# A change to a kernel

A Trainium2 kernel in raw Bass. Each change is traced through the code before it is run; then its result is given, and at the end why.

## The inputs

From the reference program:

~~~python
kernel_name = 'mk_perceiver_d1_seqx_r4_dd0b7d'
~~~

The reference program's inputs, by name, type and shape:

~~~text
x: float32 [16, 64, 256]
ctx_1024: float32 [16, 1601, 256]
L0_xattn_Wq: float32 [256, 512]
L0_xattn_Wk: float32 [256, 512]
L0_xattn_Wv: float32 [256, 512]
L0_xattn_Wo: float32 [512, 256]
L0_xattn_bo: float32 [256]
L0_attn_Wq: float32 [256, 256]
L0_attn_bq: float32 [256]
L0_attn_Wk: float32 [256, 256]
L0_attn_bk: float32 [256]
L0_attn_Wv: float32 [256, 256]
L0_attn_bv: float32 [256]
L0_attn_Wo: float32 [256, 256]
L0_attn_bo: float32 [256]
L0_ffn_w_gate: float32 [1024, 256]
L0_ffn_w_up: float32 [1024, 256]
L0_ffn_w_down: float32 [256, 1024]
~~~

## The kernel

This version passes the check below. Parts that the changes do not touch are left out, as marked.

~~~python
from contextlib import ExitStack
import concourse.bass as bass
from concourse import mybir
F32 = mybir.dt.float32
F32R = mybir.dt.float32r
BF16 = mybir.dt.bfloat16
ACT = mybir.ActivationFunctionType
ALU = mybir.AluOpType
AX = mybir.AxisListType
P = 128
BANK = 512
ROUND = 1.5 * 2.0 ** 23
MASKED = -1e30
def perceiver_layer(nc, a, out):
    NB, S, D = a["x"].shape
# ... lines 16 to 20 left out
    KD = D // P
    NJ = NH // 2
# ... lines 23 to 43 left out
    with ExitStack() as ctx:
# ... lines 45 to 48 left out
        ps = [ctx.enter_context(nc.psum_tensor(f"bank{i}", [P, BANK], F32)) for i in range(8)]
# ... lines 50 to 71 left out
        prob = sb("prob", [P, 2, NJ, M])
# ... lines 73 to 89 left out
        PW = 2 * P
        up8 = sb("up8", [P, KD * F], BF16)
        w_q8 = [heads[:, :, 0:PW].bitcast(BF16), up8[:, :].rearrange("p (n c) -> p n c", n=NJ),
                heads[:, :, PW:2 * PW].bitcast(BF16)]
# ... lines 94 to 110 left out
        WO1, (AQ, AK, AV, AO) = parts_at(0, NJ), (parts_at(NJ * D + i * KD * D, KD) for i in range(4))
        both = prob[:, :, :, :].rearrange("p t j m -> p t (j m)")
        x_a = both[:, :, 0:D]
        q_sb = both[:, 0, D:D + KD * PW].rearrange("p (t o r) -> p t o r", t=2, o=KD)
        k_sb = both[:, 1, D:D + KD * PW].rearrange("p (t o r) -> p t o r", t=2, o=KD)
        at = D + KD * PW
# ... lines 117 to 121 left out
        x_f = both[:, :, at:at + D]
# ... lines 123 to 127 left out
        xn_a = both[:, :, at:at + D]
        xq8 = both[:, :, at:at + D].bitcast(BF16)
        xq, xqT = xq8[:, :, 0:D], xq8[:, :, D:2 * D]
# ... lines 131 to 135 left out
        h_in = pair_parts(0, NJ, PW)
        xT = pair_parts(NJ * PW, KD, PW)
        oT = pair_parts((NJ + KD) * PW, KD, PW)
        raw_n_f = raw_n[:, :, :, :].rearrange("p a t d -> p (a t d)")
        VC = 4 * AD + 2
# ... lines 141 to 143 left out
        bo2_bc = raw_n_f[:, at:at + D]
        hq8 = sq_raw.bitcast(BF16)
        hq, hqT = hq8[:, :, 0:F], hq8[:, :, F:2 * F]
        a_ps, f_ps = ps[0:4], ps[4:8]
# ... lines 148 to 200 left out
        T = {name: sem("t_" + name) for name in (
            "heads_hi", "heads_lo", "y1", "x1", "stats1", "mv1", "var1", "rstd1", "xn1", "xt", "xt_hi", "xt_lo",
            "k_ps", "q_ps", "v_ps", "k_sb", "q_sb", "k_act", "k_dve", "v_sb", "score", "smax", "shifted", "exp",
            "turned", "turned_out", "pv", "rinv", "o", "ot", "ot_hi", "ot_lo", "y2", "bias",
            "x2", "kept", "stats2", "mv2", "var2", "rstd2", "xn2", "amax", "aclip", "ainv", "ascale",
            "xround", "xq", "xqt", "xqt_out", "gate", "up", "relu", "relu2", "hid", "hmax", "a2", "c", "hraw", "habs",
# ... lines 207 to 221 left out
        wclip_ok = sem("wclip_ok")
        wround_ok = sem("wround_ok")
        wq8_ok = sem("wq8_ok")
        hidk_ok = sem("hidk_ok")
        bo_ok = sem("bo_ok")
        def is_last(p):
            return isinstance(p, int) and p == RT // 2 - 1
# ... lines 229 to 231 left out
        def starts(b):
            return isinstance(b, int) and b == 0
# ... lines 234 to 243 left out
        def _(sp):
# ... lines 245 to 314 left out
            sp.dma_start(bo2_bc, a["aBo"].partition_broadcast(P)).then_inc(ld_bo2, 16)
# ... lines 316 to 322 left out
        def _(pool):
# ... lines 324 to 344 left out
            def batch(b, pair, zero, more_t):
                split_n(b, 1)
                split_n(b, 2)
                if zero:
                    pool.wait_ge(ot_ok, pair * 2)
                    for tile in (acc_hi, acc_lo):
                        half = nhalf[:, 0:1].unsqueeze(2).broadcast_to([P, KD, NQ])
# ... lines 352 to 380 left out
            pool.tensor_tensor(xs[:, :, :], xs[:, :, :], bo_bc.unsqueeze(1).broadcast_to([P, RT, D]),
                               ALU.add).then_inc(bo_ok, 1)
# ... lines 383 to 389 left out
            batch(NB - 2, PAIRS - 1, False, False)
            def split_square(n, slot_):
                pool.wait_ge(sq_hi_ok, n + 1)
                pool.tensor_tensor(ct_lo_f[:, n * 4 * D:(n + 1) * 4 * D], sq_raw[:, slot_, :],
                                   ct_hi_f[:, n * 4 * D:(n + 1) * 4 * D].bitcast(F32), ALU.subtract
                                   ).then_inc(sq_lo_ok, 1)
            split_square(0, 0)
            split_n(NB - 1, 1)
            split_square(1, 1)
            split_n(NB - 1, 2)
            split_n(NB - 1, 3)
            pool.wait_ge(n_lo_ok, NB * NG)
            pool.memset(raw_n_f[:, 0:2 * FT * VC], 0.0).then_inc(zero_v, 1)
            pool.wait_ge(zero_v, 1)
            for h in range(2):
                pool.memset(v_blk[h * S:(h + 1) * S, :, :, 4 * AD + h:4 * AD + h + 1], 1.0).then_inc(zero_v, 1)
            pool.wait_ge(zero_v, 3)
            split_square(2, 0)
            pool.wait_ge(ld_bo2, 16)
            def rstd_of(n, stage, p):
                pool.wait_ge(T["var" + stage], p + 1)
                pool.tensor_tensor(rstd_p[:, n, :], var_p[:, n, :], nhalf[:, 0:2], ALU.pow).then_inc(T["rstd" + stage], 1)
            def keep_x(p):
# ... lines 413 to 425 stand in the diff
            keep_x(RT // 2 - 1)
        @block.scalar
        def _(act):
            def split_t(b, c, scored):
                lo, hi = CH[c]
                if scored:
                    act.wait_ge(score_ok, b * NS + (NS // 2 + 2 * (c + 1) - NS))
                act.wait_ge(ld_t[c % 2], (b * 2 + (c // 2 + 1)) * 16)
                act.activation(ct_hi[:, :, lo:hi], raw_t[:, c % 2, :, 0:hi - lo], ACT.Copy).then_inc(t_hi_ok, 1)
            def split_n(b, g, read):
                lo, hi = GR[g]
                n = cols(hi - 1)
                if read:
                    act.wait_ge(pv_ok, b * NT + (hi - NT))
                act.wait_ge(ld_n[g % 2], (b * 2 + (g // 2 + 1)) * 16)
                act.activation(cn_hi[0:n, lo:hi, :], raw_n[0:n, g % 2, 0:hi - lo, :], ACT.Copy).then_inc(n_hi_ok, 1)
            def exps(b, par, j):
                act.wait_ge(nmax_ok, b * 2 + (j // 2 + 1))
                act.activation(prob[:, par, j, :], prob[:, par, j, :], ACT.Exp, bias=nmax[:, par, j:j + 1],
                               scale=1.0, accum_out=rsum[:, par, j:j + 1]).then_inc(exp_ok, 1)
            def split_qp(pair, g):
                m, k = g // KD, g % KD
                act.wait_ge(qp_ok, pair * NG_Q + (g + 1))
                act.activation(qp_hi[:, :, k, 2 * m * P:2 * (m + 1) * P].rearrange("p b (j r) -> p j b r", j=2),
                               pair_ps[g % 2], ACT.Copy).then_inc(qp_hi_ok, 1)
            def split_acc(b, par):
                act.wait_ge(pv_ok, b * NT + NT)
                for k in range(KD):
                    act.activation(acc_hi[:, par, k, :], acc_ps[par][k][:, :], ACT.Copy).then_inc(acc_hi_ok, 1)
            def split_p(b, par, t):
                s, n = slot(par, t), cols(t)
                act.wait_ge(turn_ok, b * NT + (t + 1))
                act.activation(pt_hi[0:n, s, :], turn_ps[s][0:n, :], ACT.Copy).then_inc(pt_hi_ok, 1)
            def heads_in(p):
                act.activation(h_in[0], heads[:, :, bass.ds(p * PW, PW)], ACT.Copy).then_inc(T["heads_hi"], 1)
            def split_square(n, slot_):
                act.wait_ge(ld_sq[n], 16 if n == 0 else 32)
                act.activation(ct_hi_f[:, n * 4 * D:(n + 1) * 4 * D], sq_raw[:, slot_, :], ACT.Copy).then_inc(sq_hi_ok, 1)
# ... lines 464 to 489 left out
            def take_rows(h):
                for r in range(h * RT // 2, (h + 1) * RT // 2):
                    act.wait_ge(xt_ok, r + 1)
                    act.activation(xnT[:, :, r * P:(r + 1) * P],
                                   turn_ps[r % 2][:, 0:D].rearrange("p (k q) -> p k q", k=KD), ACT.Copy
# ... lines 495 to 498 left out
            def take_q(h, js):
                for j in js:
                    act.wait_ge(q_ok, h * NJ + j + 1)
                    act.activation(heads[:, j, h * BANK:(h + 1) * BANK], misc_ps[j % 2][:, :], ACT.Copy).then_inc(q_out, 1)
# ... lines 503 to 514 left out
            take_q(1, (0, 1))
            exps(0, 0, 3)
            take_q(1, (2, 3))
            split_p(0, 0, 0)
            split_t(1, 2, True)
            split_t(1, 3, True)
            batch(0, 0, 0, True, True)
            with act.Fori(0, PAIRS - 2) as i:
                batch(i * 2 + 1, 1, i, False, True)
                batch(i * 2 + 2, 0, i + 1, True, True)
            batch(NB - 3, 1, PAIRS - 2, False, True)
            batch(NB - 2, 0, PAIRS - 1, False, False)
            split_square(0, 0)
            split_square(1, 1)
            batch(NB - 1, 1, PAIRS - 1, False, False, False)
            split_acc(NB - 1, 1)
            def round_weights(n):
                act.wait_ge(wscale_ok, 1)
                act.activation(w_raw[n], w_raw[n], ACT.Copy, bias=ROUND, scale=w_scale[:, n:n + 1]).then_inc(wround_ok, 1)
            round_weights(0)
            round_weights(1)
            act.wait_ge(ld_b, 48)
            act.activation(bias_q[:, :], bias_qkv[:, 0, :], ACT.Copy, scale=AD ** -0.5).then_inc(biasq_ok, 1)
# ... lines 538 to 544 stand in the diff
                    act.wait_ge(T[name + "_ps"], p + 1)
                    for o in range(KD):
                        act.activation(o_sb_[:, :, o, :], a_ps[bank][:, o * PW:(o + 1) * PW].rearrange("p (t r) -> p t r", t=2),
                                       ACT.Identity, bias=bias[:, o:o + 1], scale=scale).then_inc(T[name + "_sb"], 1)
                    if name == "k":
                        act.wait_ge(T["k_sb"], p * 2 + 2)
# ... lines 551 to 561 stand in the diff
                    for o in range(2):
                        act.activation(relu[:, t, o * BANK:(o + 1) * BANK], f_ps[2 * t + o][:, :], ACT.Relu
                                       ).then_inc(T["relu"], 1)
            def square_gate(p):
                for t in range(2):
                    act.wait_ge(T["relu"], p * 4 + (2 * t + 2))
                    act.activation(relu[:, t, :], relu[:, t, :], ACT.Square).then_inc(T["relu2"], 1)
            def exp_turn(p):
                for t in range(2):
                    act.wait_ge(T["shifted"], p * 4 + (2 * t + 2))
                    act.activation(soft[:, t, :, :], soft[:, t, :, :], ACT.Exp).then_inc(T["exp"], 1)
                for t in range(2):
                    act.wait_ge(T["turned"], p * 2 + (t + 1))
                    for o in range(2):
                        act.activation(pT[:, t, 4 * o:4 * o + 4, :],
                                       a_ps[2 * t + o][:, :].rearrange("p (g r) -> p g r", g=4), ACT.Copy
                                       ).then_inc(T["turned_out"], 1)
            def round_hidden(p):
                act.wait_ge(T["hscale"], p + 1)
                for t in range(2):
                    act.activation(hid[:, t, :], hid[:, t, :], ACT.Copy, bias=ROUND, scale=hscale[:, t:t + 1]
                                   ).then_inc(T["hround"], 1)
# ... lines 584 to 590 stand in the diff
                    act.wait_ge(T["ht"], p * 2 + (t + 1))
                    act.activation(hqT[:, t, :], f_ps[2 * t][:, :].bitcast(BF16), ACT.Copy).then_inc(T["ht_out"], 1)
            def step(pa, pf):
                if pa is not None:
                    split_x(pa)
# ... lines 596 to 603 stand in the diff
                    take_gate(pf)
                    square_gate(pf)
                if pa is not None:
                    exp_turn(pa)
                if pf is not None:
                    round_hidden(pf)
                if pa is not None:
                    split_o(pa)
                if pf is not None:
                    take_hq(pf)
            step(0, None)
            with act.Fori(0, RT // 2 - 2) as i:
                step(i + 1, i)
            step(RT // 2 - 1, RT // 2 - 2)
            step(None, RT // 2 - 1)
        @block.vector
        def _(dve):
            def take_scores(b, par, n):
                j, c = group(n)
                lo, hi = CH[c]
                dve.wait_ge(score_ok, b * NS + (n + 1))
                dve.tensor_scalar(prob[:, par, j, lo:hi], score_ps[n % 2][:, 0:hi - lo], SCALE, None,
                                  ALU.mult, ALU.max, accum_out=cmax[:, par, j, c:c + 1]).then_inc(score_out, 1)
# ... lines 627 to 630 left out
            def normalise(b, par, j):
# ... lines 632 to 634 left out
                dve.tensor_scalar(prob[:, par, j, :], prob[:, par, j, :], rinv[:, par, j:j + 1], None,
                                  ALU.mult).then_inc(prob_ok, 1)
# ... lines 637 to 641 left out
            def place_q(pair, m):
# ... lines 643 to 650 left out
                for n, q, hi, lo in parts:
                    dve.tensor_scalar(hi, q, 1.0, None, ALU.mult).then_inc(qs_hi_ok, 1)
# ... lines 653 to 666 left out
            def take_heads(pair):
                for m in range(2):
                    dve.wait_ge(ot_ok, pair * 2 + (m + 1))
                    for h in range(2):
                        rows = slice(h * DH, (h + 1) * DH)
                        dve.tensor_scalar(heads[rows, 2 * m:2 * m + 2, bass.ds(pair * 2 * S, 2 * S)]
                                          .rearrange("p j (b q) -> p j b q", b=2),
                                          pair_ps[m][rows, :, :, h * S:(h + 1) * S], 1.0, None,
                                          ALU.mult).then_inc(heads_ok, 1)
            def heads_in(p):
                src = heads[:, :, bass.ds(p * PW, PW)]
                dve.wait_ge(T["heads_hi"], p + 1)
                dve.tensor_tensor(h_in[1], src, h_in[0].bitcast(F32), ALU.subtract).then_inc(T["heads_lo"], 1)
            def batch(b, par, pair, fold, after, more_n=True):
                for t in range(NT):
# ... lines 682 to 704 left out
                    else:
                        if t == 6:
                            heads_in(0)
                        if t in (2, 4, 8):
                            n = t // 3
                            dve.wait_ge(ld_f[n], 16)
                            dve.tensor_reduce(w_abs[:, n:n + 1], w_raw[n], AX.X, ALU.add, apply_absolute_value=True
                                              ).then_inc(wabs_ok, 1)
                        if t == 11:
                            dve.wait_ge(wsum_ok, 1)
                            dve.tensor_scalar(w_mean[:, :], score_ps[1][:, 0:3], 1.0 / (D * F), QEPS, ALU.mult, ALU.max
# ... lines 716 to 719 left out
            for h in range(2):
# ... lines 721 to 728 left out
                dve.tensor_scalar(veps[:, h * HR:(h + 1) * HR], mv[:, h * HR:(h + 1) * HR, 1], EPS, None, ALU.add
                                  ).then_inc(ln_v, 1)
            for h in range(2):
                dve.wait_ge(ln_p, h + 1)
                for r in range(h * HR, (h + 1) * HR):
                    dve.tensor_scalar(xn(r), xs[:, r, :], mv[:, r, 0:1], rstd[:, r:r + 1],
                                      ALU.subtract, ALU.mult).then_inc(xn_ok, 1)
# ... lines 736 to 762 left out
                batch(i * 2 + 2, 0, i + 1, True, True)
            batch(NB - 3, 1, PAIRS - 2, False, False)
            batch(NB - 2, 0, PAIRS - 1, False, True)
            batch(NB - 1, 1, PAIRS - 1, False, False, False)
            split_acc(NB - 1, 1)
            def weights_q(n):
                dve.wait_ge(wround_ok, n + 1)
                dve.tensor_scalar(w_q8[n], w_raw[n].rearrange("p (n c) -> p n c", n=NJ), ROUND - 1.0, ROUND, ALU.max, ALU.subtract).then_inc(wclip_ok, 1)
                dve.wait_ge(wclip_ok, n + 1)
                dve.tensor_scalar(w_q8[n], w_q8[n], 1.0, None, ALU.min).then_inc(wq8_ok, 1)
            def statistics(n, stage, p, x):
                for t in range(2):
                    dve.wait_ge(T["x" + stage], p * 2 + (t + 1))
                    dve.bn_stats(stats_p[:, n, t, :], x[:, t, :]).then_inc(T["stats" + stage], 1)
                for t in range(2):
                    dve.wait_ge(T["stats" + stage], p * 2 + (t + 1))
                    dve.memset(spare[:, n * 2 + t:n * 2 + t + 1], 0.0)
                    dve.bn_aggr(mv_p[:, n, t, :], stats_p[:, n, t, :]).then_inc(T["mv" + stage], 1)
                dve.wait_ge(T["mv" + stage], p * 2 + 2)
                dve.tensor_scalar(var_p[:, n, :], mv_p[:, n, :, 1], EPS, None, ALU.add).then_inc(T["var" + stage], 1)
            def normalise_rows(n, stage, p, x, xn_):
                dve.wait_ge(T["rstd" + stage], p + 1)
                for t in range(2):
# ... lines 786 to 798 stand in the diff
                for h in range(ACT_HEADS, HO):
                    dve.tensor_scalar(k_blk[:, :, :, h, :], keys, own[:, h:h + 1], None, ALU.mult).then_inc(T["k_dve"], 1)
                for t in range(2):
                    dve.wait_ge(T["v_ps"], p * 2 + (t + 1))
                    for b in range(2):
                        for h in range(2):
                            dve.tensor_scalar(
                                v_blk[h * S:(h + 1) * S, t, :, (2 * b + h) * AD:(2 * b + h + 1) * AD],
                                a_ps[2 * t + 1][b * S:(b + 1) * S, 0:D].rearrange("p (g h d) -> p g h d", h=2, d=AD)[:, :, h, :],
                                1.0, None, ALU.mult).then_inc(T["v_sb"], 1)
            def take_scores_a(p):
                for t in range(2):
                    dve.wait_ge(T["score"], p * 2 + (t + 1))
                    for o in range(2):
                        dve.tensor_reduce(nmax_a[:, t, o * HO:(o + 1) * HO],
                                          a_ps[2 * t + o][:, :].rearrange("p (h k) -> p h k", h=HO),
                                          AX.X, ALU.max, negate=True).then_inc(T["smax"], 1)
                    for o in range(2):
                        dve.wait_ge(T["smax"], p * 4 + (2 * t + o + 1))
                        dve.tensor_tensor(soft[:, t, o * HO:(o + 1) * HO, :],
                                          a_ps[2 * t + o][:, :].rearrange("p (h k) -> p h k", h=HO),
                                          nmax_a[:, t, o * HO:(o + 1) * HO].unsqueeze(2).broadcast_to([P, HO, S]),
                                          ALU.add).then_inc(T["shifted"], 1)
            def take_outputs(p):
                for t in range(2):
                    dve.wait_ge(T["pv"], p * 2 + (t + 1))
                    for o in range(2):
                        sums = a_ps[2 * t + o][:, 0:4 * VC].rearrange("p (g c) -> p g c", c=VC)
                        dve.reciprocal(rinv_a[:, t, o * HO:(o + 1) * HO].rearrange("p (g h) -> p g h", h=2),
                                       sums[:, :, 4 * AD:VC]).then_inc(T["rinv"], 1)
                    for o in range(2):
                        dve.wait_ge(T["rinv"], p * 4 + (2 * t + o + 1))
                        for b in range(2):
                            rows = slice(b * S, (b + 1) * S)
                            sums = a_ps[2 * t + o][rows, 0:4 * VC].rearrange("p (g c) -> p g c", c=VC)
                            dve.tensor_tensor(
                                o_sb[rows, t, o * P:(o + 1) * P].rearrange("p (g h d) -> p g h d", h=2, d=AD),
                                sums[:, :, 2 * b * AD:2 * (b + 1) * AD].rearrange("p g (h d) -> p g h d", h=2),
                                rinv_a[rows, t, o * HO:(o + 1) * HO].rearrange("p (g h) -> p g h", h=2).unsqueeze(3)
                                .broadcast_to([S, 4, 2, AD]), ALU.mult).then_inc(T["o"], 1)
# ... lines 839 to 852 stand in the diff
                    dve.tensor_reduce(amax[:, t:t + 1], xn_f[:, t, :], AX.X, ALU.max, apply_absolute_value=True
                                      ).then_inc(T["amax"], 1)
                dve.wait_ge(T["amax"], p * 2 + 2)
                dve.tensor_scalar(aclip[:, :], amax[:, :], QEPS, None, ALU.max).then_inc(T["aclip"], 1)
                dve.wait_ge(T["aclip"], p + 1)
                dve.reciprocal(ainv[:, :], aclip[:, :]).then_inc(T["ainv"], 1)
                dve.wait_ge(T["ainv"], p + 1)
                dve.tensor_scalar(ascale[:, :], ainv[:, :], QMAX, None, ALU.mult).then_inc(T["ascale"], 1)
                dve.wait_ge(T["ascale"], p + 1)
                for t in range(2):
                    dve.tensor_scalar(xn_f[:, t, :], xn_f[:, t, :], ascale[:, t:t + 1], ROUND, ALU.mult, ALU.add
                                      ).then_inc(T["xround"], 1)
                for t in range(2):
                    dve.wait_ge(T["xround"], p * 2 + (t + 1))
                    dve.tensor_scalar(xq[:, t, :], xn_f[:, t, :], ROUND, None, ALU.subtract).then_inc(T["xq"], 1)
            def scale_of_hidden(p):
                dve.tensor_tensor(a2[:, :], aclip[:, :], aclip[:, :], ALU.mult).then_inc(T["a2"], 1)
                dve.wait_ge(T["a2"], p + 1)
                dve.scalar_tensor_tensor(out=c_h[:, :], in0=a2[:, :], scalar=hid_k[:, 1:2], in1=aclip[:, :],
                                         op0=ALU.mult, op1=ALU.mult).then_inc(T["c"], 1)
            def hidden(p):
                for t in range(2):
                    dve.wait_ge(T["relu2"], p * 2 + (t + 1))
                    dve.wait_ge(T["up"], p * 2 + (t + 1))
                    for o in range(2):
                        here = slice(o * BANK, (o + 1) * BANK)
                        dve.tensor_tensor(hid[:, t, here], f_ps[2 * t + o][:, :], relu[:, t, here], ALU.mult
                                          ).then_inc(T["hid"], 1)
                for t in range(2):
# ... lines 882 to 887 stand in the diff
                dve.wait_ge(T["hraw"], p + 1)
                dve.tensor_scalar(habs[:, :], hraw[:, :], QEPS, None, ALU.max).then_inc(T["habs"], 1)
                dve.wait_ge(T["habs"], p + 1)
                dve.reciprocal(hinv[:, :], habs[:, :]).then_inc(T["hinv"], 1)
                dve.wait_ge(T["hinv"], p + 1)
                dve.scalar_tensor_tensor(out=hscale[:, :], in0=hinv[:, :], scalar=QMAX, in1=c_h[:, :],
                                         op0=ALU.mult, op1=ALU.mult).then_inc(T["hscale"], 1)
                dve.tensor_scalar(out_k[:, :], habs[:, :], hid_k[:, 2:3], None, ALU.mult).then_inc(T["out_k"], 1)
            def quantise_hidden(p):
                for t in range(2):
                    dve.wait_ge(T["hround"], p * 2 + (t + 1))
                    dve.tensor_scalar(hq[:, t, :], hid[:, t, :], ROUND, None, ALU.subtract).then_inc(T["hq"], 1)
            def add_ffn(p):
                dve.wait_ge(T["out_k"], p + 1)
                dve.wait_ge(T["kept"], p + 1)
                for t in range(2):
                    dve.wait_ge(T["y3"], p * 2 + (t + 1))
# ... lines 905 to 914 stand in the diff
                if pa is not None:
                    split_x(pa)
                if pf is not None:
# ... lines 918 to 923 stand in the diff
                    dve.wait_ge(T["heads_lo"], 2)
                    weights_q(2)
                if pf is not None:
                    scale_of_hidden(pf)
                if pa is not None:
                    take_scores_a(pa)
                if pf is not None:
                    hidden(pf)
# ... lines 932 to 950 stand in the diff
                                     op0=ALU.mult, op1=ALU.mult).then_inc(hidk_ok, 1)
            dve.wait_ge(hidk_ok, 1)
            dve.tensor_tensor(hid_k[:, 1:2], hid_k[:, 0:1], w_mean[:, 1:2], ALU.mult).then_inc(hidk_ok, 1)
            dve.tensor_scalar(hid_k[:, 2:3], w_mean[:, 2:3], 1.0 / QMAX, None, ALU.mult).then_inc(hidk_ok, 1)
            dve.wait_ge(hidk_ok, 3)
            dve.wait_ge(masks_ok, 6)
            for h in range(2):
                dve.tensor_copy(causal[h * S:(h + 1) * S, :], causal2[h * S:(h + 1) * S, h, :]).then_inc(causal_ok, 1)
            dve.wait_ge(zero_v, 3)
            dve.wait_ge(bo_ok, 1)
            step(0, None)
            with dve.Fori(0, RT // 2 - 2) as i:
                step(i + 1, i)
            step(RT // 2 - 1, RT // 2 - 2)
            step(None, RT // 2 - 1)
        @block.tensor
        def _(pe):
            def fold_q(pair, g):
                m, k = g // KD, g % KD
                if k == 0:
                    pe.wait_ge(qs_ok, pair * 4 + (2 * m + 2))
                if g >= 2:
                    pe.wait_ge(qp_lo_ok, pair * NG_Q + (g - 1))
                for j in (2 * m, 2 * m + 1):
                    for i, (w, q) in enumerate(((wk_hi, qs_hi), (wk_hi, qs_lo), (wk_lo, qs_hi))):
                        last = pe.matmul(pair_ps[g % 2][:, j % 2, :, :], w[:, j, k * P:(k + 1) * P], q[:, j, :, :],
                                         start=(j == 2 * m and i == 0), stop=(i == 2), skip_group_check=True)
                last.then_inc(qp_ok, 1)
            def scores(b, par, pair, n, first):
# ... lines 980 to 990 left out
                for i, (q, c_t) in enumerate(parts):
                    for k in range(KD):
                        last = pe.matmul(o, q[:, par, k, j * P:(j + 1) * P], c_t[:, k, lo:lo + w],
                                         start=(i == 0 and k == 0), stop=(i == 2 and k == KD - 1))
                last.then_inc(score_ok, 1)
            def turn(b, par, t):
# ... lines 997 to 999 left out
                for j in range(NJ):
                    last = pe.transpose(turn_ps[s][0:n, j * P:(j + 1) * P], prob[:, par, j, t * P:t * P + n],
                                        ident[:, :])
                last.then_inc(turn_ok, 1)
            def pv(b, par, t):
# ... lines 1005 to 1009 left out
                for k in range(KD):
                    parts = ((cn_hi, pt_hi), (cn_hi, pt_lo), (cn_lo, pt_hi))
                    for i, (c_n, p_t) in enumerate(parts):
                        last = pe.matmul(acc_ps[par][k][:, :], c_n[0:n, t, k * P:(k + 1) * P], p_t[0:n, s, :],
                                         start=(t == 0 and i == 0), stop=(t == NT - 1 and i == 2),
                                         skip_group_check=True)
                last.then_inc(pv_ok, 1)
            def head_outputs(pair):
                pe.wait_ge(acc_lo_ok, pair * 2 * KD + 2 * KD)
                for j in range(NJ):
                    for i, (w, s) in enumerate(((wv_hi, acc_hi), (wv_hi, acc_lo), (wv_lo, acc_hi))):
                        for k in range(KD):
                            last = pe.matmul(pair_ps[j // 2][:, j % 2, :, :], w[:, k, j * P:(j + 1) * P],
                                             s[:, :, k, j * P:(j + 1) * P], start=(j % 2 == 0 and i == 0 and k == 0),
                                             stop=(i == 2 and k == KD - 1), skip_group_check=True)
                    if j % 2 == 1:
                        last.then_inc(ot_ok, 1)
# ... lines 1027 to 1054 left out
            def turn_rows(h):
                for r in range(h * RT // 2, (h + 1) * RT // 2):
# ... lines 1057 to 1059 left out
                    for k in range(KD):
                        last = pe.transpose(turn_ps[r % 2][:, k * P:(k + 1) * P], xn(r)[:, k * P:(k + 1) * P],
                                            ident[:, :])
                    last.then_inc(xt_ok, 1)
            def project_q(h):
                pe.wait_ge(xt_out, (h + 1) * RT // 2)
                for j in range(NJ):
# ... lines 1067 to 1069 left out
                    for k in range(KD):
                        last = pe.matmul(misc_ps[n % 2][:, :], wq[:, k, j * P:(j + 1) * P],
                                         xnT[:, k, h * BANK:(h + 1) * BANK], start=(k == 0), stop=(k == KD - 1))
                    last.then_inc(q_ok, 1)
# ... lines 1074 to 1085 left out
            turn(0, 0, 0)
            batch(0, 0, 0, True, False)
            with pe.Fori(0, PAIRS - 2) as i:
                batch(i * 2 + 1, 1, i, False, False)
                batch(i * 2 + 2, 0, i + 1, True, True)
            batch(NB - 3, 1, PAIRS - 2, False, False)
            batch(NB - 2, 0, PAIRS - 1, False, True)
            batch(NB - 1, 1, PAIRS - 1, False, False, False)
            def project(o, moving, weights, nk, cols_):
                mh, ml = moving
                wh, wl = weights
                for i, (m, w) in enumerate(((mh, wh), (mh, wl), (ml, wh))):
                    for k in range(nk):
                        last = pe.matmul(o, m[:, k, cols_], w[:, k, :], start=(i == 0 and k == 0),
                                         stop=(i == 2 and k == nk - 1), skip_group_check=True)
                return last
            def of_tile(t):
                return slice(t * P, (t + 1) * P)
            def cross_out(p):
                pe.wait_ge(T["heads_lo"], p + 1)
                for t in range(2):
                    project(a_ps[2 * t][:, 0:D], h_in, WO1, NJ, of_tile(t)).then_inc(T["y1"], 1)
            def turn_x(p):
# ... lines 1109 to 1115 stand in the diff
                pe.wait_ge(T["xt_lo"], p + 1)
                for name, bank, (wh, wl) in (("k_ps", 0, AK), ("q_ps", 2, AQ)):
                    first = True
                    for o in range(KD):
                        for n, (w, x_t) in enumerate(((wh, xT[0]), (wh, xT[1]), (wl, xT[0]))):
                            for k in range(KD):
                                last = pe.matmul(a_ps[bank][:, o * PW:(o + 1) * PW], w[:, k, o * P:(o + 1) * P],
                                                 x_t[:, k, :], start=first, stop=(n == 2 and k == KD - 1),
# ... lines 1124 to 1129 stand in the diff
                for t in range(2):
                    pe.wait_ge(T["xq"], p * 2 + (t + 1))
                    for k in range(KD):
# ... lines 1133 to 1140 stand in the diff
                        pe.wait_ge(T["relu"], p * 4 + (2 * t + 2))
                    for o in range(2):
                        for k in range(KD):
                            last = pe.matmul(f_ps[2 * t + o][:, :], xqT[:, t, k * P:(k + 1) * P],
                                             w_q8[m][:, 2 * k + o, :], start=(k == 0), stop=(k == KD - 1))
                    last.then_inc(T[name], 1)
            def scores_a(p):
                for t in range(2):
                    if t == 0:
                        pe.wait_ge(T["k_act"], p * ACT_HEADS + ACT_HEADS)
                        pe.wait_ge(T["k_dve"], p * (HO - ACT_HEADS) + (HO - ACT_HEADS))
                        pe.wait_ge(T["q_sb"], p * 2 + 2)
                    pe.wait_ge(T["v_sb"], p * 8 + (4 * t + 4))
                    for o in range(KD):
                        pe.matmul(a_ps[2 * t + o][:, :], ident16[:, :],
                                  causal[:, :].unsqueeze(1).broadcast_to([P, HO, S]), start=True, stop=False,
                                  skip_group_check=True)
                        for b in range(2):
# ... lines 1159 to 1166 stand in the diff
                                            soft[:, t, 2 * g:2 * g + 2, :], ident[:, :])
                    last.then_inc(T["turned"], 1)
            def values(p):
                for t in range(2):
                    pe.wait_ge(T["turned_out"], p * 4 + (2 * t + 2))
                    for g in range(FT):
                        last = pe.matmul(a_ps[2 * t + g // 4][:, g % 4 * VC:(g % 4 + 1) * VC], pT[:, t, g, :],
                                         v_blk[:, t, g, :], start=(g % 4 == 0), stop=True, skip_group_check=True)
                    last.then_inc(T["pv"], 1)
            def turn_o(p):
# ... lines 1177 to 1189 stand in the diff
                    for g in range(FT):
                        last = pe.transpose(f_ps[2 * t][:, :].bitcast(BF16)[:, g * P:(g + 1) * P],
                                            hq[:, t, g * P:(g + 1) * P], ident16[:, :])
                    last.then_inc(T["ht"], 1)
            def ffn_out(p):
                for t in range(2):
                    pe.wait_ge(T["ht_out"], p * 2 + (t + 1))
                    for g in range(FT):
                        last = pe.matmul(f_ps[2 * t + 1][:, 0:D], hqT[:, t, g * P:(g + 1) * P],
                                         w_q8[2][:, g // 2, g % 2 * D:(g % 2 + 1) * D], start=(g == 0), stop=(g == FT - 1))
                    last.then_inc(T["y3"], 1)
            def step(pa, pf):
                if pa is not None:
                    qkv(pa)
                if pf is not None:
                    turn_xq(pf)
# ... lines 1206 to 1227 stand in the diff
            turn_x(0)
            pe.wait_ge(sq_lo_ok, 3)
            pe.wait_ge(causal_ok, 2)
            step(0, None)
            pe.wait_ge(wq8_ok, 3)
            with pe.Fori(0, RT // 2 - 2) as i:
                step(i + 1, i)
            step(RT // 2 - 1, RT // 2 - 2)
            step(None, RT // 2 - 1)
def kernel(**inputs):
    import numpy as np
    import concourse.bacc as bacc
    from concourse import mybir as _mybir
    from concourse.bass_utils import run_bass_kernel_spmd
    def arr(name):
        return np.asarray(inputs[name])
    laid = {
        "x": arr("x"),
        "ctx_nat": arr("ctx_1024"),
        "ctx_t": arr("ctx_1024").transpose(0, 2, 1),
        "xWq": arr("L0_xattn_Wq"),
        "xWkT": arr("L0_xattn_Wk").T,
        "xWv": arr("L0_xattn_Wv"),
# ... lines 1251 to 1273 left out
~~~

## The check

Each version is built for the chip and then run in the instruction-level simulator with its race detector on. The run must end, and the outputs must be finite and agree with the reference within bounds. A version can fail by a data race, a semaphore race, a deadlock, NaN or inf, wrong values, a read of memory that it has not written, or a refusal by the build. The simulator fills memory that was never written with NaN and refuses most reads of bytes that still belong to an earlier tile.

## Change 1, to the kernel above

~~~diff
--- before.py
+++ after.py
@@ -413,13 +413,17 @@
                 pool.tensor_copy(xs[:, bass.ds(p * 2, 2), :], x_f).then_inc(T["kept"], 1)
             def add_bias(p):
                 pool.wait_ge(T["xn1"], p * 2 + 2)
-                pool.tensor_tensor(x_a, x_a, bo2_bc.unsqueeze(1).broadcast_to([P, 2, D]), ALU.add
+                if not starts(p):
+                    pool.wait_ge(T["xn2"], p * 2)
+                    pool.wait_ge(T["kept"], p)
+                pool.tensor_tensor(x_f, x_a, bo2_bc.unsqueeze(1).broadcast_to([P, 2, D]), ALU.add
                                    ).then_inc(T["bias"], 1)
             rstd_of(0, "1", 0)
+            pool.wait_ge(wq8_ok, 2)
             add_bias(0)
             with pool.Fori(0, RT // 2 - 1) as i:
+                rstd_of(0, "1", i + 1)
                 rstd_of(1, "2", i)
-                rstd_of(0, "1", i + 1)
                 keep_x(i)
                 add_bias(i + 1)
             rstd_of(1, "2", RT // 2 - 1)
@@ -538,7 +542,7 @@
             act.wait_ge(biasq_ok, 1)
             def split_x(p):
                 act.wait_ge(T["xt"], p + 1)
-                act.activation(xT[0], a_ps[1][:, :].rearrange("p (k r) -> p k r", k=KD), ACT.Copy).then_inc(T["xt_hi"], 1)
+                act.activation(xT[0], a_ps[2][:, :].rearrange("p (k r) -> p k r", k=KD), ACT.Copy).then_inc(T["xt_hi"], 1)
             def take_qk(p):
                 for name, o_sb_, bank, bias, scale in (("k", k_sb, 0, bias_qkv[:, 1, :], 1.0),
                                                        ("q", q_sb, 2, bias_q[:, :], AD ** -0.5)):
@@ -551,11 +555,6 @@
                         for h in range(ACT_HEADS):
                             act.activation(k_blk[:, :, :, h, :], keys, ACT.Copy, scale=own[:, h:h + 1]
                                            ).then_inc(T["k_act"], 1)
-            def take_xq(p):
-                act.wait_ge(T["xqt"], p * 2 + 2)
-                for t in range(2):
-                    act.activation(xqT[:, t, :], f_ps[2 * t + 1][:, :].bitcast(BF16)[:, 0:D], ACT.Copy
-                                   ).then_inc(T["xqt_out"], 1)
             def take_gate(p):
                 for t in range(2):
                     act.wait_ge(T["gate"], p * 2 + (t + 1))
@@ -584,7 +583,7 @@
             def split_o(p):
                 act.wait_ge(T["ot"], p + 1)
                 for k in range(KD):
-                    act.activation(oT[0][:, k, :], a_ps[0][:, k * PW:(k + 1) * PW], ACT.Identity,
+                    act.activation(oT[0][:, k, :], a_ps[1][:, k * PW:(k + 1) * PW], ACT.Identity,
                                    bias=bias_qkv[:, 2, k:k + 1], scale=1.0).then_inc(T["ot_hi"], 1)
             def take_hq(p):
                 for t in range(2):
@@ -596,8 +595,6 @@
                     if pf is None:
                         round_weights(2)
                     take_qk(pa)
-                if pf is not None:
-                    take_xq(pf)
                 if pa is not None and not is_last(pa):
                     heads_in(pa + 1)
                 if pf is not None:
@@ -786,13 +783,15 @@
                     dve.tensor_scalar(xn_[:, t, :], x[:, t, :], mv_p[:, n, t, 0:1], rstd_p[:, n, t:t + 1],
                                       ALU.subtract, ALU.mult).then_inc(T["xn" + stage], 1)
             def add_cross(p):
+                if not starts(p):
+                    dve.wait_ge(T["bias"], p)
                 for t in range(2):
                     dve.wait_ge(T["y1"], p * 2 + (t + 1))
                     dve.tensor_tensor(x_a[:, t, :].unsqueeze(1), a_ps[2 * t][:, 0:D].unsqueeze(1),
                                       xs[:, bass.ds(p * 2 + t, 1), :], ALU.add).then_inc(T["x1"], 1)
             def split_x(p):
                 dve.wait_ge(T["xt_hi"], p + 1)
-                dve.tensor_tensor(xT[1], a_ps[1][:, :].rearrange("p (k r) -> p k r", k=KD), xT[0].bitcast(F32),
+                dve.tensor_tensor(xT[1], a_ps[2][:, :].rearrange("p (k r) -> p k r", k=KD), xT[0].bitcast(F32),
                                   ALU.subtract).then_inc(T["xt_lo"], 1)
             def take_kv(p):
                 dve.wait_ge(T["k_sb"], p * 2 + 2)
@@ -839,14 +838,19 @@
             def split_o(p):
                 dve.wait_ge(T["ot_hi"], p * 2 + 2)
                 for k in range(KD):
-                    dve.scalar_tensor_tensor(out=oT[1][:, k, :], in0=a_ps[0][:, k * PW:(k + 1) * PW],
+                    dve.scalar_tensor_tensor(out=oT[1][:, k, :], in0=a_ps[1][:, k * PW:(k + 1) * PW],
                                              scalar=bias_qkv[:, 2, k:k + 1], in1=oT[0][:, k, :].bitcast(F32),
                                              op0=ALU.add, op1=ALU.subtract).then_inc(T["ot_lo"], 1)
             def add_attention(p):
                 dve.wait_ge(T["bias"], p + 1)
                 for t in range(2):
                     dve.wait_ge(T["y2"], p * 2 + (t + 1))
-                    dve.tensor_tensor(x_f[:, t, :], a_ps[2 * t + 1][:, 0:D], x_a[:, t, :], ALU.add).then_inc(T["x2"], 1)
+                    dve.tensor_tensor(x_f[:, t, :], a_ps[3 - 2 * t][:, 0:D], x_f[:, t, :], ALU.add).then_inc(T["x2"], 1)
+            def take_xq(p):
+                for t in range(2):
+                    dve.wait_ge(T["xqt"], p * 2 + (t + 1))
+                    dve.tensor_scalar(xqT[:, t, :], f_ps[2 * t + 1][:, :].bitcast(BF16)[:, 0:D], 1.0, None, ALU.mult
+                                      ).then_inc(T["xqt_out"], 1)
             def quantise_x(p):
                 for t in range(2):
                     dve.wait_ge(T["xn2"], p * 2 + (t + 1))
@@ -882,6 +886,7 @@
                     dve.wait_ge(T["hid"], p * 4 + (2 * t + 2))
                     dve.tensor_reduce(hmax[:, t:t + 1], hid[:, t, :], AX.X, ALU.max, apply_absolute_value=True
                                       ).then_inc(T["hmax"], 1)
+            def hidden_scales(p):
                 dve.wait_ge(T["hmax"], p * 2 + 2)
                 dve.wait_ge(T["c"], p + 1)
                 dve.tensor_tensor(hraw[:, :], hmax[:, :], c_h[:, :], ALU.mult).then_inc(T["hraw"], 1)
@@ -905,10 +910,6 @@
                     dve.scalar_tensor_tensor(out=xs[:, bass.ds(p * 2 + t, 1), :], in0=f_ps[2 * t + 1][:, 0:D].unsqueeze(1),
                                              scalar=out_k[:, t:t + 1], in1=xs[:, bass.ds(p * 2 + t, 1), :],
                                              op0=ALU.mult, op1=ALU.add).then_inc(T["x3"], 1)
-            def norm_cross(p):
-                add_cross(p)
-                statistics(0, "1", p, x_a)
-                normalise_rows(0, "1", p, x_a, xn_a)
             def step(pa, pf):
                 if pf is not None:
                     normalise_rows(1, "2", pf, x_f, xn_f)
@@ -918,6 +919,8 @@
                     quantise_x(pf)
                 if pa is not None:
                     take_kv(pa)
+                if pf is not None:
+                    take_xq(pf)
                 if pa is not None and not is_last(pa):
                     heads_in(pa + 1)
                 if pf is None:
@@ -932,19 +935,23 @@
                 if pa is not None:
                     take_outputs(pa)
                 if pf is not None:
+                    hidden_scales(pf)
                     quantise_hidden(pf)
                 if pa is not None:
+                    if not is_last(pa):
+                        add_cross(pa + 1)
+                        statistics(0, "1", pa + 1, x_a)
                     split_o(pa)
-                    if pf is not None:
-                        dve.wait_ge(T["kept"], pf + 1)
+                    if not is_last(pa):
+                        normalise_rows(0, "1", pa + 1, x_a, xn_a)
                     add_attention(pa)
                     statistics(1, "2", pa, x_f)
-                    if not is_last(pa):
-                        norm_cross(pa + 1)
                 if pf is not None:
                     add_ffn(pf)
             weights_q(0)
-            norm_cross(0)
+            add_cross(0)
+            statistics(0, "1", 0, x_a)
+            normalise_rows(0, "1", 0, x_a, xn_a)
             weights_q(1)
             take_heads(PAIRS - 1)
             dve.scalar_tensor_tensor(out=hid_k[:, 0:1], in0=w_mean[:, 0:1], scalar=QMAX ** -3, in1=w_mean[:, 0:1],
@@ -1109,7 +1116,7 @@
                 pe.wait_ge(T["xn1"], p * 2 + 2)
                 for t in range(2):
                     for k in range(KD):
-                        last = pe.transpose(a_ps[1][:, k * PW + t * P:k * PW + (t + 1) * P],
+                        last = pe.transpose(a_ps[2][:, k * PW + t * P:k * PW + (t + 1) * P],
                                             xn_a[:, t, k * P:(k + 1) * P], ident[:, :])
                 last.then_inc(T["xt"], 1)
             def qkv(p):
@@ -1124,6 +1131,8 @@
                                                  skip_group_check=True)
                                 first = False
                     last.then_inc(T[name], 1)
+                if not starts(p):
+                    pe.wait_ge(T["x2"], p * 2)
                 for t in range(2):
                     project(a_ps[2 * t + 1][:, 0:D], xT, AV, KD, of_tile(t)).then_inc(T["v_ps"], 1)
             def turn_xq(p):
@@ -1133,8 +1142,8 @@
                         last = pe.transpose(f_ps[2 * t + 1][:, :].bitcast(BF16)[:, k * P:(k + 1) * P],
                                             xq[:, t, k * P:(k + 1) * P], ident16[:, :])
                     last.then_inc(T["xqt"], 1)
-            def inner(p, m, name):
-                for t in range(2):
+            def inner(p, m, name, ts=(0, 1)):
+                for t in ts:
                     if m == 0:
                         pe.wait_ge(T["xqt_out"], p * 2 + (t + 1))
                     else:
@@ -1159,8 +1168,8 @@
                             last = pe.matmul(a_ps[2 * t + o][b * S:(b + 1) * S, :], q_sb[:, t, o, b * S:(b + 1) * S],
                                              k_blk[:, t, 2 * o + b, :, :], start=False, stop=True, skip_group_check=True)
                     last.then_inc(T["score"], 1)
-            def turn_soft(p):
-                for t in range(2):
+            def turn_soft(p, ts):
+                for t in ts:
                     pe.wait_ge(T["exp"], p * 2 + (t + 1))
                     for g in range(FT):
                         last = pe.transpose(a_ps[2 * t + g // 4][:, g % 4 * P:(g % 4 + 1) * P],
@@ -1177,13 +1186,13 @@
                 pe.wait_ge(T["o"], p * 8 + 8)
                 for t in range(2):
                     for k in range(KD):
-                        last = pe.transpose(a_ps[0][:, k * PW + t * P:k * PW + (t + 1) * P],
+                        last = pe.transpose(a_ps[1][:, k * PW + t * P:k * PW + (t + 1) * P],
                                             o_sb[:, t, k * P:(k + 1) * P], ident[:, :])
                 last.then_inc(T["ot"], 1)
             def attention_out(p):
                 pe.wait_ge(T["ot_lo"], p * 2 + 2)
                 for t in range(2):
-                    project(a_ps[2 * t + 1][:, 0:D], oT, AO, KD, of_tile(t)).then_inc(T["y2"], 1)
+                    project(a_ps[3 - 2 * t][:, 0:D], oT, AO, KD, of_tile(t)).then_inc(T["y2"], 1)
             def turn_hq(p):
                 for t in range(2):
                     pe.wait_ge(T["hq"], p * 2 + (t + 1))
@@ -1206,22 +1215,24 @@
                     inner(pf, 0, "gate")
                 if pa is not None:
                     scores_a(pa)
-                if pf is not None:
-                    inner(pf, 1, "up")
+                for t in range(2):
+                    if pf is not None:
+                        inner(pf, 1, "up", (t,))
+                    if pa is not None:
+                        turn_soft(pa, (t,))
                 if pa is not None:
-                    turn_soft(pa)
                     values(pa)
                     turn_o(pa)
+                    if not is_last(pa):
+                        cross_out(pa + 1)
                 if pf is not None:
                     turn_hq(pf)
                 if pa is not None:
                     attention_out(pa)
                     if not is_last(pa):
-                        cross_out(pa + 1)
+                        turn_x(pa + 1)
                 if pf is not None:
                     ffn_out(pf)
-                if pa is not None and not is_last(pa):
-                    turn_x(pa + 1)
             pe.wait_ge(sq_lo_ok, 1)
             cross_out(0)
             head_outputs(PAIRS - 1)
~~~

### Trace

1. Hunks in order.
 - Pool: `add_bias` writes `x_f` instead of `x_a` and, when not `starts(p)`, waits on `xn2` and `kept`. There is a new `wait_ge(wq8_ok, 2)`, and the two `rstd_of` calls swap.
 - ACT: `split_x` reads `a_ps[2]`, `split_o` reads `a_ps[1]`, and `take_xq` is removed.
 - DVE: `add_cross` waits on `bias`. `split_x` and `split_o` change banks. `add_attention` reads `a_ps[3 - 2 * t]` plus `x_f`. `take_xq` arrives. `hidden_scales` is split off and moved. `norm_cross` is spread over the step, and the `kept` wait is dropped.
 - PE: `turn_x` uses bank 2, V projection waits on `x2`, `inner` and `turn_soft` interleave, `turn_o` uses bank 1, and `attention_out` uses banks 3 then 1. `cross_out` and `turn_x` for pa+1 move earlier.

2. Can `add_bias` overwrite a live `x_f`? Trip i issues `add_bias(i + 1)`, which waits `xn2 >= 2(i+1)` and `kept >= i+1`. `xn2` reaches that count when both rows of `normalise_rows(1, "2", i, x_f, xn_f)` have read `x_f`, and `kept` when `keep_x(i)` has copied it. The `bn_stats` reads feed mv2 and so precede `xn2`. For p=0 there is no earlier `x_f`, only older tenants of `prob`.

3. Older tenants: the weight staging `w_raw` may lie in `both`. `wq8_ok >= 2` follows `weights_q(0)` and `weights_q(1)`, whose reads of `w_raw[0]` and `w_raw[1]` are then over. `w_raw[2]` is read later, in `step(0, None)`. Its placement and the value of `at` for `x_f` are in left-out lines, so that overlap cannot be decided. For plane 1, `add_bias(0)` waits `xn1 >= 2`, which needs y1, issued on PE after the last batch's transposes of `prob`.

4. `x_a` reuse. `add_cross(pa + 1)` waits `bias >= pa+1`, so `add_bias(pa)` has read `x_a`. `add_attention` no longer reads it. The dropped `kept >= pf+1` is carried by `bias >= pa+1`, since `add_bias(pa)` waited `kept >= pa`, and pa = pf+1.

5. `xn_a` and `xq8` are cut from the same columns `at:at + D` on adjacent lines. Is `xqT(pf)` still being read when `normalise_rows(0, "1", pa + 1, ...)` writes `xn_a`? DVE has passed `hidden(pf)`, which waits `up >= 2pf+2`, so the last reader of `xqT` is done. Conversely `quantise_x(pf)` writes over `xn_a(pa)`. DVE `split_x(pa)` stands before it and waits `xt_hi`, which follows `xt` from `turn_x(pa)`. Both directions are closed by waits.

6. `take_xq` on DVE: a bf16 read of PSUM into SBUF with multiply by 1.0 is legal, and exact. `xqt` rises once per t, and the wait is `2p + t + 1`. PE gate t waits `xqt_out >= 2p+t+1` before overwriting banks f 2t and 2t+1. At t=0 that is f banks 0 and 1, while DVE reads f bank 3 for t=1. ACT lost its `xqt` wait. Its next related wait is `gate`, which follows `xqt_out`, and DVE issued that after `hidden(pf-1)` read `relu`.

7. The a banks over one step, pa=1, pf=0.
 - K goes to bank 0 and Q to bank 2 after `xt_lo >= 2`, so both readers of bank 2's transposed x are finished, and y1 was consumed before `xn1`.
 - V goes to banks 1 and 3 after `x2 >= 2`, the two reads of `add_attention(0)`.
 - Scores t=0 take banks 0 and 1 after `k_act`, `k_dve`, `q_sb` and `v_sb >= 12`. Scores t=1 take 2 and 3 after `v_sb >= 16`.
 - `turn_soft` and `values` keep their `exp` and `turned_out` waits.
 - `turn_o` takes bank 1 after `o >= 16`, so all four banks are drained (8 increments a step).
 - `cross_out(2)` takes banks 0 and 2 beside ACT reading bank 1, which is a different bank.
 - `attention_out` waits `ot_lo >= 4`, then writes 3, then 1. DVE's split waited both `ot_hi`, so bank 1 has no reader.
 - `turn_x(2)` takes bank 2 after `xn1 >= 6`, beyond both y1 reads.

8. First trip: does the new bank 2 for `turn_x(0)` meet the preceding phase? `cross_out(0)` already wrote bank 2, and `xn1 >= 2` covers its read. `head_outputs(PAIRS - 1)` runs after it on `pair_ps`. DVE `take_heads` precedes `split_x(0)`, so `xt_lo` covers it before K or V.

9. Does the new order cycle? DVE tail: `take_outputs(pa)`, `hidden_scales`, `quantise_hidden`, `add_cross(pa+1)`, statistics, `split_o`, `normalise_rows`, `add_attention`, statistics of `x_f`, `add_ffn`. PE: values, `turn_o`, `cross_out(pa+1)`, `turn_hq`, `attention_out`, `turn_x(pa+1)`, `ffn_out`. ACT: `exp_turn`, `round_hidden`, `split_o`, `take_hq`. y1 needs only `o` and the earlier `heads_lo`. `hround` needs `hscale`, which is issued before it is awaited. `turn_x` needs `xn1`, whose rstd comes from Pool.

10. Pool at trip i: `rstd_of(0, "1", i + 1)` waits `var1 >= i+2`, produced in DVE `step(i)` before `var2 = i+1`. The swap therefore matches DVE's order; the old order would have blocked. DVE `normalise_rows(0)` needs only that first rstd. `bias >= i+1` came from the preceding trip. Trips run to i = RT/2−2, so i+1 ends at the last pair, where `is_last` suppresses a further cross. For symbolic i+1, `is_last` and `starts` are False, as the waits need.

11. Interleaved up and `turn_soft`: up t=1 stands behind `exp >= 2pa+1`, which needs `shifted`. DVE issues `take_scores_a` before `hidden`, and ACT finishes `take_gate` and `square_gate` before `exp_turn`. No edge returns to `up`.

12. `stats_p[:, 0]`, `mv_p[:, 0]` and `var_p[:, 0]` are rewritten for pa+1 after `rstd1` and `xn1` of pa. `rstd_p[:, 0]` is rewritten after `add_bias(i)` waited `xn1 >= 2i+2`, and `rstd_p[:, 1]` after the `xn2` wait. `c_h` and `hmax` stay intact until `hidden_scales`, and their waits moved with it.

13. Values: x + bo then + attention is the same sum, in a different buffer. `y2` t=0 is in bank 3 and is read from bank 3; t=1 likewise in bank 1.

14. Weighing: no printed line gives a fault. The riskiest new access is the early write of `x_f` by `add_bias`. Its steady state is closed by the `xn2` and `kept` waits, and its first write by `wq8_ok >= 2`, except for the unseen placement of `w_raw[2]`. The forecast is a pass.

Verdict before the run: it passes the check (chance of passing: 83 in 100).

### Result

The version passed the check.

## Why change 1 passed

A near version failed with a data race:

~~~text
RaceCondition: Single-core race (core 0)
WRITE(prob) without proper synchronization with prior op READ(prob) which is DVE instruction #831, but this WRITE is only synchronized with DVE instructions through #830.
Prior Instruction I-2149 : DVE TensorScalarPtr wait:S[wround_ok]>=2 out=[dt.bfloat16@up8_set:[[2048, 128], [1, 2048]]] in=[dt.float32@prob_set+2048:[[12808, 128], [1, 2048]], 12582911, 12582912] op0=AluOpType.max reverse0=False op1=AluOpType.subtract reverse1=False apply_transpose=False is_tensor_scalar_addr=False is_scalar_tensor_tensor=False is_tensor_tensor_scan=False negate_second_output=False  update:S[wclip_ok]++1
[cut]
~~~

From that version to this one:

~~~diff
--- before.py
+++ after.py
@@ -420,4 +420,5 @@
                                    ).then_inc(T["bias"], 1)
             rstd_of(0, "1", 0)
+            pool.wait_ge(wq8_ok, 2)
             add_bias(0)
             with pool.Fori(0, RT // 2 - 1) as i:
~~~

Rule, from the code and the message: a write into `prob` needs a wait that covers every earlier read of those bytes, and a wait on one DVE increment covers DVE's own work only up to it.

DVE issues `weights_q(0)`, `add_cross(0)`, `statistics`, `normalise_rows`, then `weights_q(1)`. Pool's `add_bias(0)` waits only for `xn1 >= 2`, the last increment of `normalise_rows`, so `weights_q(1)` stands outside it. This change sends its output from `x_a` to `x_f`, further along in `prob`.

The near version lacks `pool.wait_ge(wq8_ok, 2)`. Its message names the unordered read: DVE #831, waiting `wround_ok>=2`, reading `prob_set+2048` for 2048 elements into `up8_set`. That is the first instruction of `weights_q(1)`. The write was ordered only through #830. The message as cut does not name the writer; `add_bias(0)` writing `x_f` is likely, since the added line stands directly before it.

With the line, `wq8_ok` reaches 2 only at the last instruction of `weights_q(1)`, which itself waits `wclip_ok >= 2`, incremented by #831. The read has then completed.

In the earlier passing kernel `add_bias(0)` wrote `x_a`, `both[:, :, 0:D]`. With `D` no more than 2048 this lies below the +2048 range in plane 0, so the location of the output protected it.

On a chip. No chip run of this version is shown, and a pass in the simulator leaves that open.

The trace in hindsight. The forecast was right. Step 3 decided it: `wq8_ok >= 2` puts the reads of `w_raw[0]` and `w_raw[1]` before the first write of `x_f`, and step 14 names that as the riskiest access. Step 3 left the placement of `w_raw[2]` and the value of `at` open, and step 14 repeats the first; the pass shows no conflict there in the simulator only. Step 8 rested on the unprinted banks of `pair_ps`: its `xt_lo` argument covers K and V but not the write of `turn_x(0)` into bank 2. The pass shows no conflict there in the simulator.

To carry over. When an instruction's output moves to another part of a reused buffer, list the former tenants of the new columns and check that its first write waits for their last reader, including a reader issued on the same engine after the semaphore increment already awaited.
